# Storing the attention residual x1 from the scalar engine's DMA queue instead of the sync engine's, with the sync queue's loads reordered around it

A Trainium2 kernel in raw Bass, reviewed for correctness before it was run.

## The reference

~~~python
import numpy as np
import jax
import jax.numpy as jnp
def _softmax(x, axis=-1):
    return jax.nn.softmax(x, axis=axis)
def _gelu(x):
    return jax.nn.gelu(x, approximate=True)
def _silu(x):
    return jax.nn.silu(x)
def _sigmoid(x):
    return jax.nn.sigmoid(x)
def _layernorm(x, axis=-1, eps=1e-05):
    m = jnp.mean(x, axis=axis, keepdims=True)
    v = jnp.var(x, axis=axis, keepdims=True)
    return (x - m) / jnp.sqrt(v + eps)
def _scatter_add(tgt, idx, src, axis=0):
    return tgt.at[idx].add(src)
def _segment_sum(src, seg, n):
    return jax.ops.segment_sum(src, seg, n)
kernel_name = 'mk_adaln_d1_jaxref_r8_7d505d'
def setup_inputs(seed: int=0):
    np.random.seed(seed)
    _w = jnp.asarray
    def _L0_attn_setup():
        import jax, jax.numpy as jnp
        import numpy as np
        BATCH = 2
        SEQLEN = 512
        D_MODEL = 128
        EXPAND = 2
        D_STATE = 128
        HEADDIM = 64
        D_CONV = 4
        NGROUPS = 1
        D_INNER = EXPAND * D_MODEL
        NHEADS = D_INNER // HEADDIM
        CONV_DIM = D_INNER + 2 * NGROUPS * D_STATE
        D_IN_PROJ = 2 * D_INNER + 2 * NGROUPS * D_STATE + NHEADS
        EPS = 1e-05
        def _mamba2_forward(X, W_in, conv_w, conv_b, dt_bias, A_log, D, norm_w, W_out):
            b, l, _ = X.shape
            zxbcdt = jnp.einsum('bld,ed->ble', X, W_in)
            z = zxbcdt[..., :D_INNER]
            xBC = zxbcdt[..., D_INNER:D_INNER + CONV_DIM]
            dt = zxbcdt[..., D_INNER + CONV_DIM:]
            xBC_t = jnp.transpose(xBC, (0, 2, 1))
            conv = jax.lax.conv_general_dilated(xBC_t, conv_w[:, None, :], window_strides=(1,), padding=[(D_CONV - 1, 0)], feature_group_count=CONV_DIM, dimension_numbers=('NCH', 'OIH', 'NCH'))
            xBC = jax.nn.silu(jnp.transpose(conv + conv_b[None, :, None], (0, 2, 1)))
            x = xBC[..., :D_INNER].reshape(b, l, NHEADS, HEADDIM)
            Bm = xBC[..., D_INNER:D_INNER + D_STATE]
            Cm = xBC[..., D_INNER + D_STATE:]
            dt = jax.nn.softplus(dt + dt_bias)
            A = -jnp.exp(A_log)
            dA = jnp.exp(dt * A)
            def step(h, inp):
                dA_t, dtx_t, B_t, C_t = inp
                h = h * dA_t[:, :, None, None] + dtx_t[..., None] * B_t[:, None, None, :]
                y = jnp.einsum('bhpn,bn->bhp', h, C_t)
                return (h, y)
            dtx = dt[..., None] * x
            h0 = jnp.zeros((b, NHEADS, HEADDIM, D_STATE), X.dtype)
            xs = (jnp.transpose(dA, (1, 0, 2)), jnp.transpose(dtx, (1, 0, 2, 3)), jnp.transpose(Bm, (1, 0, 2)), jnp.transpose(Cm, (1, 0, 2)))
            _, ys = jax.lax.scan(step, h0, xs)
            y = jnp.transpose(ys, (1, 0, 2, 3)) + D[None, None, :, None] * x
            y = y.reshape(b, l, D_INNER)
            y = y * jax.nn.silu(z)
            y = y * jax.lax.rsqrt(jnp.mean(jnp.square(y), axis=-1, keepdims=True) + EPS) * norm_w
            return jnp.einsum('ble,de->bld', y, W_out)
        key = jax.random.key(seed)
        ks = jax.random.split(key, 8)
        s = 0.02
        return {'X': jax.random.normal(ks[0], (BATCH, SEQLEN, D_MODEL), jnp.float32), 'W_in': jax.random.normal(ks[1], (D_IN_PROJ, D_MODEL), jnp.float32) * s, 'conv_w': jax.random.normal(ks[2], (CONV_DIM, D_CONV), jnp.float32) * 0.2, 'conv_b': jnp.zeros((CONV_DIM,), jnp.float32), 'dt_bias': jax.random.uniform(ks[3], (NHEADS,), jnp.float32) * 0.1, 'A_log': jnp.log(jax.random.uniform(ks[4], (NHEADS,), jnp.float32, minval=1.0, maxval=16.0)), 'D': jnp.ones((NHEADS,), jnp.float32), 'norm_w': jnp.ones((D_INNER,), jnp.float32), 'W_out': jax.random.normal(ks[5], (D_MODEL, D_INNER), jnp.float32) * s}
    _L0_attn_in = _L0_attn_setup()
    def _L0_ffn_setup():
        import jax, jax.numpy as jnp
        import numpy as np
        B, S, H, DFF, E, K = (2, 256, 128, 256, 8, 2)
        def _moe(x, Wg, W1, b1, W2, b2, W3, b3):
            Bm, Sm, Hm = x.shape
            xt = x.reshape(-1, Hm)
            gout = xt @ Wg.T
            topv, topi = jax.lax.top_k(gout, K)
            w = jax.nn.softmax(topv, axis=-1)
            comb = jnp.einsum('tke,tk->te', jax.nn.one_hot(topi, E, dtype=x.dtype), w)
            g = jnp.einsum('th,efh->etf', xt, W1) + b1[:, None, :]
            v = jnp.einsum('th,efh->etf', xt, W2) + b2[:, None, :]
            h = jax.nn.silu(g) * v
            eo = jnp.einsum('etf,ehf->eth', h, W3) + b3[:, None, :]
            out = jnp.einsum('eth,te->th', eo, comb)
            return out.reshape(Bm, Sm, Hm)
        key = jax.random.key(seed)
        ks = jax.random.split(key, 8)
        sc_h = 1.0 / np.sqrt(H)
        sc_f = 1.0 / np.sqrt(DFF)
        x = jax.random.normal(ks[0], (B, S, H), dtype=jnp.float32)
        Wg = jax.random.uniform(ks[1], (E, H), jnp.float32, -sc_h, sc_h)
        W1 = jax.random.uniform(ks[2], (E, DFF, H), jnp.float32, -sc_h, sc_h)
        b1 = jax.random.uniform(ks[3], (E, DFF), jnp.float32, -sc_h, sc_h)
        W2 = jax.random.uniform(ks[4], (E, DFF, H), jnp.float32, -sc_h, sc_h)
        b2 = jax.random.uniform(ks[5], (E, DFF), jnp.float32, -sc_h, sc_h)
        W3 = jax.random.uniform(ks[6], (E, H, DFF), jnp.float32, -sc_f, sc_f)
        b3 = jax.random.uniform(ks[7], (E, H), jnp.float32, -sc_f, sc_f)
        return {'x': x, 'Wg': Wg, 'W1': W1, 'b1': b1, 'W2': W2, 'b2': b2, 'W3': W3, 'b3': b3}
    _L0_ffn_in = _L0_ffn_setup()
    _L0_c = _w((lambda *s: np.random.randn(*s).astype(np.float32) * 0.05)(16, 128))
    _L0_wmod = _w((lambda *s: np.random.randn(*s).astype(np.float32) * 0.05)(128, 6 * 128) * 128 ** (-0.5))
    _d = {'L0_attn_X': _L0_attn_in['X'], 'L0_attn_W_in': _L0_attn_in['W_in'], 'L0_attn_conv_w': _L0_attn_in['conv_w'], 'L0_attn_conv_b': _L0_attn_in['conv_b'], 'L0_attn_dt_bias': _L0_attn_in['dt_bias'], 'L0_attn_A_log': _L0_attn_in['A_log'], 'L0_attn_D': _L0_attn_in['D'], 'L0_attn_norm_w': _L0_attn_in['norm_w'], 'L0_attn_W_out': _L0_attn_in['W_out'], 'L0_ffn_Wg': _L0_ffn_in['Wg'], 'L0_ffn_W1': _L0_ffn_in['W1'], 'L0_ffn_b1': _L0_ffn_in['b1'], 'L0_ffn_W2': _L0_ffn_in['W2'], 'L0_ffn_b2': _L0_ffn_in['b2'], 'L0_ffn_W3': _L0_ffn_in['W3'], 'L0_ffn_b3': _L0_ffn_in['b3'], 'L0_c': _L0_c, 'L0_wmod': _L0_wmod}
    _x0 = _d['L0_attn_X']
    _d['L0_attn_X'] = jax.random.normal(jax.random.fold_in(jax.random.key(seed), 1), (16, 512, 128), dtype=_x0.dtype)
    del _x0
    return _d
def reference(L0_attn_X, L0_attn_W_in, L0_attn_conv_w, L0_attn_conv_b, L0_attn_dt_bias, L0_attn_A_log, L0_attn_D, L0_attn_norm_w, L0_attn_W_out, L0_ffn_Wg, L0_ffn_W1, L0_ffn_b1, L0_ffn_W2, L0_ffn_b2, L0_ffn_W3, L0_ffn_b3, L0_c, L0_wmod):
    def _L0_attn_ref(X, W_in, conv_w, conv_b, dt_bias, A_log, D, norm_w, W_out):
        import jax, jax.numpy as jnp
        import numpy as np
        BATCH = 2
        SEQLEN = 512
        D_MODEL = 128
        EXPAND = 2
        D_STATE = 128
        HEADDIM = 64
        D_CONV = 4
        NGROUPS = 1
        D_INNER = EXPAND * D_MODEL
        NHEADS = D_INNER // HEADDIM
        CONV_DIM = D_INNER + 2 * NGROUPS * D_STATE
        D_IN_PROJ = 2 * D_INNER + 2 * NGROUPS * D_STATE + NHEADS
        EPS = 1e-05
        def _mamba2_forward(X, W_in, conv_w, conv_b, dt_bias, A_log, D, norm_w, W_out):
            b, l, _ = X.shape
            zxbcdt = jnp.einsum('bld,ed->ble', X, W_in)
            z = zxbcdt[..., :D_INNER]
            xBC = zxbcdt[..., D_INNER:D_INNER + CONV_DIM]
            dt = zxbcdt[..., D_INNER + CONV_DIM:]
            xBC_t = jnp.transpose(xBC, (0, 2, 1))
            conv = jax.lax.conv_general_dilated(xBC_t, conv_w[:, None, :], window_strides=(1,), padding=[(D_CONV - 1, 0)], feature_group_count=CONV_DIM, dimension_numbers=('NCH', 'OIH', 'NCH'))
            xBC = jax.nn.silu(jnp.transpose(conv + conv_b[None, :, None], (0, 2, 1)))
            x = xBC[..., :D_INNER].reshape(b, l, NHEADS, HEADDIM)
            Bm = xBC[..., D_INNER:D_INNER + D_STATE]
            Cm = xBC[..., D_INNER + D_STATE:]
            dt = jax.nn.softplus(dt + dt_bias)
            A = -jnp.exp(A_log)
            dA = jnp.exp(dt * A)
            def step(h, inp):
                dA_t, dtx_t, B_t, C_t = inp
                h = h * dA_t[:, :, None, None] + dtx_t[..., None] * B_t[:, None, None, :]
                y = jnp.einsum('bhpn,bn->bhp', h, C_t)
                return (h, y)
            dtx = dt[..., None] * x
            h0 = jnp.zeros((b, NHEADS, HEADDIM, D_STATE), X.dtype)
            xs = (jnp.transpose(dA, (1, 0, 2)), jnp.transpose(dtx, (1, 0, 2, 3)), jnp.transpose(Bm, (1, 0, 2)), jnp.transpose(Cm, (1, 0, 2)))
            _, ys = jax.lax.scan(step, h0, xs)
            y = jnp.transpose(ys, (1, 0, 2, 3)) + D[None, None, :, None] * x
            y = y.reshape(b, l, D_INNER)
            y = y * jax.nn.silu(z)
            y = y * jax.lax.rsqrt(jnp.mean(jnp.square(y), axis=-1, keepdims=True) + EPS) * norm_w
            return jnp.einsum('ble,de->bld', y, W_out)
        return _mamba2_forward(X, W_in, conv_w, conv_b, dt_bias, A_log, D, norm_w, W_out)
    def _L0_ffn_ref(x, Wg, W1, b1, W2, b2, W3, b3):
        import jax, jax.numpy as jnp
        import numpy as np
        B, S, H, DFF, E, K = (2, 256, 128, 256, 8, 2)
        def _moe(x, Wg, W1, b1, W2, b2, W3, b3):
            Bm, Sm, Hm = x.shape
            xt = x.reshape(-1, Hm)
            gout = xt @ Wg.T
            topv, topi = jax.lax.top_k(gout, K)
            w = jax.nn.softmax(topv, axis=-1)
            comb = jnp.einsum('tke,tk->te', jax.nn.one_hot(topi, E, dtype=x.dtype), w)
            g = jnp.einsum('th,efh->etf', xt, W1) + b1[:, None, :]
            v = jnp.einsum('th,efh->etf', xt, W2) + b2[:, None, :]
            h = jax.nn.silu(g) * v
            eo = jnp.einsum('etf,ehf->eth', h, W3) + b3[:, None, :]
            out = jnp.einsum('eth,te->th', eo, comb)
            return out.reshape(Bm, Sm, Hm)
        return _moe(x, Wg, W1, b1, W2, b2, W3, b3)
    x = L0_attn_X
    mod = (_silu(L0_c) @ L0_wmod).reshape(L0_c.shape[0], 6, 1, -1)
    sa, ca, ga, sb, cb, gb = (mod[:, 0], mod[:, 1], mod[:, 2], mod[:, 3], mod[:, 4], mod[:, 5])
    ga = (2 * (ga >= 0) - 1) * jnp.maximum(jnp.abs(ga), 0.25)
    gb = (2 * (gb >= 0) - 1) * jnp.maximum(jnp.abs(gb), 0.25)
    h = _layernorm(x, axis=-1) * (1 + ca) + sa
    x = x + ga * _L0_attn_ref(h, L0_attn_W_in, L0_attn_conv_w, L0_attn_conv_b, L0_attn_dt_bias, L0_attn_A_log, L0_attn_D, L0_attn_norm_w, L0_attn_W_out)
    h = _layernorm(x, axis=-1) * (1 + cb) + sb
    x = x + gb * _L0_ffn_ref(h, L0_ffn_Wg, L0_ffn_W1, L0_ffn_b1, L0_ffn_W2, L0_ffn_b2, L0_ffn_W3, L0_ffn_b3)
    return x
_drawn_inputs = setup_inputs
def setup_inputs(seed=0):
    import zlib
    import numpy as np
    out = dict(_drawn_inputs(seed))
    spreads = {'L0_attn_conv_b': (0.0, 0.1), 'L0_attn_D': (1.0, 0.6), 'L0_attn_norm_w': (1.0, 0.6)}
    factors = {'L0_attn_dt_bias': 45.532,
     'L0_attn_A_log': 8.0,
     'L0_ffn_Wg': 3.195,
     'L0_ffn_W1': 3.07,
     'L0_ffn_b1': 8.0,
     'L0_ffn_W2': 2.99,
     'L0_ffn_b2': 8.0,
     'L0_ffn_W3': 2.973,
     'L0_ffn_b3': 8.0}
    for name, (base, spread) in spreads.items():
        noise = np.random.default_rng([zlib.crc32(name.encode()), seed]).standard_normal(out[name].shape)
        drawn = base * np.exp(spread * noise) if base else spread * noise
        out[name] = jnp.asarray(drawn.astype(out[name].dtype))
    for name, factor in factors.items():
        out[name] = (out[name] * factor).astype(out[name].dtype)
    return out
~~~

## The kernel before

This version passed the check below.

Parts that the change does not touch are left out, as marked.

~~~python
import math
from contextlib import ExitStack
import concourse.bass as bass
from concourse import mybir
ALU = mybir.AluOpType
ACT = mybir.ActivationFunctionType
AX = mybir.AxisListType
F32 = mybir.dt.float32
F32R = mybir.dt.float32r
BF16 = mybir.dt.bfloat16
U32 = mybir.dt.uint32
I32 = mybir.dt.int32
P = 128
B = 16
L = 512
C = L // P
D = 128
DI = 256
NH = 4
HD = DI // NH
NCT = 4
KC = 4
E = 8
FT = 2
EPS = 1e-5
SA, CA, GA, SB, CB, GB = range(6)
NP = B // 2
J = 2 * C
CS = C * 2 * NH
TR = 256
NTOK = B * L
PT = 2 * 2 * L // TR
LAG = E - 1
NTILES = NP * PT + LAG
FIRST = TR
REGION = 18432
KT = NTOK // TR + 1
DUMP = E * REGION + FIRST
XR = 3
WR, XSR = 4, 7
DOWN = 2 * FT * P
B12 = DOWN + FT * D
WT = B12 + 2 * FT
BR = 32
PAY = 2 * D + 2
LAST = NTILES - (PT * (NP - 1) - LAG)
TABLE = (("ident", P), ("upto", P), ("after", P), ("before", P), ("expo", J), ("experts", E), ("conv_w", NCT * KC),
# ... lines 48 to 50 left out
NTABLE = sum(n for _, n in TABLE)
def program(nc, d):
    ctx = ExitStack()
    with ctx:
        def sb(name, shape, dt=F32):
            return ctx.enter_context(nc.sbuf_tensor(name, shape, dt))
        def bank(name, n=1):
            return ctx.enter_context(nc.psum_tensor(name, [P, 512] if n == 1 else [P, n, 512], F32))
        def sem(name):
            return ctx.enter_context(nc.semaphore(name))
# ... lines 61 to 77 left out
        dt_bias, a_log, ct, wg, wdt = part["dt_bias"], part["a_log"], part["ct"], part["wg"], part["wdt"]
        x = sb("x", [P, XR, J, D])
        touch = sb("touch", [P, 4])
        stats = sb("stats", [P, J, 6])
# ... lines 82 to 179 left out
        wmod = mda[:, 1, 0:6, :]
        FX, FG, FV = bank("FX"), bank("FG"), bank("FV")
        YA, YB, S = bank("YA"), bank("YB"), bank("S")
        T = bank("T", 2)
        consts_in, win_in = sem("consts_in"), sem("win_in")
        s_vec, s_act = sem("setup_vector_step"), sem("setup_scalar_step")
        s_cs, s_mod, s_modt = sem("silu_c_ready"), sem("mod_psum"), sem("mod_ready")
        const_ready = sem("constants_ready")
        gate_psum, gate_step, gates_out = sem("gate_psum"), sem("gate_step"), sem("gates_stored")
        zero_ready, dump_set = sem("zero_ready"), sem("dump_rows_set")
        x_in = [sem(f"x_in{k}") for k in range(XR)]
        gate_a_in, gate_b_in = (sem("gate_a_in0"), sem("gate_a_in1")), (sem("gate_b_in0"), sem("gate_b_in1"))
        vec_step = sem("vector_step")
        norm1_var, norm1_rstd, norm1_shift = sem("norm1_var"), sem("norm1_rstd"), sem("norm1_shift")
        xn_ready, xt_all, h_ready = sem("xn_ready"), sem("xn_turned"), sem("h_ready")
        dt_psum, dt_taken, neg_abs_ready, exp_neg_ready, da_ready = (sem("dt_psum"), sem("dt_taken"), sem("neg_abs_ready"),
                                                                     sem("exp_neg_ready"), sem("da_ready"))
        in_psum, tap0, tapped, silued = sem("in_psum"), sem("tap0"), sem("tapped"), sem("silued")
        z_psum, z_ready = sem("z_psum"), sem("z_ready")
        mda_ready, seg_psum, decayed, fade_ready = sem("mda_ready"), sem("seg_psum"), sem("decayed"), sem("fade_ready")
        edge_psum, edge_ready = sem("edge_psum"), sem("edge_ready")
        g_psum, gm_ready, mixed = sem("g_psum"), sem("gm_ready"), sem("mixed")
        tok_psum, tok_ready = sem("tok_psum"), sem("tok_ready")
        xdt_ready, xdecay_ready, xskip_ready = sem("xdt_ready"), sem("xdecay_ready"), sem("xskip_ready")
        sn_psum, state_ready = sem("sn_psum"), sem("state_ready")
        ya_psum, yb_psum, ya_taken, yb_taken, y_ready = (sem("ya_psum"), sem("yb_psum"), sem("ya_taken"), sem("yb_taken"),
                                                         sem("y_ready"))
        sq_ready, yt_psum, yt_ready, out_psum = sem("sq_ready"), sem("yt_psum"), sem("yt_ready"), sem("out_psum")
        wo_ready, ms_ready, rstdy_ready, x1_ready = sem("wo_ready"), sem("ms_ready"), sem("rstdy_ready"), sem("x1_ready")
        norm2_var, norm2_rstd, norm2_shift = sem("norm2_var"), sem("norm2_rstd"), sem("norm2_shift")
        xn2_ready, h2_psum, h2_ready = sem("xn2_ready"), sem("h2_psum"), sem("h2_ready")
        h2tok_psum, h2tok_ready = sem("h2tok_psum"), sem("h2tok_ready")
        logit_psum, logit_taken, gap_ready, tanh_ready = (sem("logit_psum"), sem("logit_taken"), sem("gap_ready"),
                                                          sem("tanh_ready"))
        hots_ready, pos_psum, pos_taken, pos_ready = sem("hots_ready"), sem("pos_psum"), sem("pos_taken"), sem("pos_ready")
        turns_ready = sem("turns_ready")
        scattered, pads_ready, pads_set = sem("scattered"), sem("pads_ready"), sem("pads_set")
        payload_ready, second_ready, seq_ready = sem("payload_ready"), sem("second_weight_ready"), sem("seq_ready")
        wt_in = [sem(f"wt_in{k}") for k in range(WR)]
        b3_in, sel_ready = sem("b3_in"), sem("sel_ready")
        xs_in = [sem(f"xs_in{k}") for k in range(XSR)]
        xt_psum, xt_ready = sem("xt_psum"), sem("xt_ready")
        ug_psum, uv_psum, sg_ready, hid_ready = sem("ug_psum"), sem("uv_psum"), sem("sg_ready"), sem("hid_ready")
        o_psum, ro_ready, added = sem("o_psum"), sem("ro_ready"), (sem("added_even"), sem("added_odd"))
        x1_stored, pad_set = sem("x1_stored"), sem("pad_set")
        def wait(eng, s, v):
            if v > 0:
                eng.wait_ge(s, v)
        def wide(ap, n):
            return ap.unsqueeze(2).to_broadcast([P, ap.shape[1], n])
        def is_pair(p):
            return 0 <= p < NP
        def is_tile(t):
            return 0 <= t < NTILES
        def landed(eng, t):
            if t >= 0:
                eng.wait_ge(added[t % 2], 32 * (t // 2 + 1))
        def pair_of_tile(t):
            return min((t + LAG) // PT, NP - 1)
        block = ctx.enter_context(nc.Block())
        @block.sync
        def _(sp_):
            xv = d["x"].rearrange("b (c p) m -> p b c m", p=P)
            ov = d["out"][0:NTOK, :].rearrange("(b c p) m -> p b c m", p=P, c=C)
            def load_x(p):
                sp_.dma_start(x[:, p % XR, :, :].rearrange("p (k c) m -> p k c m", k=2),
                              xv[:, 2 * p:2 * p + 2, :, :]).then_inc(x_in[p % XR], 16)
            def reload_x(p):
                if p >= XR:
                    sp_.wait_ge(x1_stored, 16 * (p - XR + 1))
                    sp_.wait_ge(xn2_ready, p - XR + 1)
                    load_x(p)
            def store_x1(p):
                sp_.wait_ge(x1_ready, p + 1)
                sp_.dma_start(ov[:, 2 * p:2 * p + 2, :, :],
                              x[:, p % XR, :, :].rearrange("p (k c) m -> p k c m", k=2)).then_inc(x1_stored, 16)
            def load_gates(p):
                wait(sp_, wo_ready, p - 1)
                sp_.dma_start(gate_a[:, p % 2, :, :],
                              d["gates"][2 * p:2 * p + 2, 0:D].partition_broadcast(P)).then_inc(gate_a_in[p % 2], 16)
                wait(sp_, payload_ready, p - 1)
                sp_.dma_start(gate_b[:, p % 2, :, :],
                              d["gates"][2 * p:2 * p + 2, D:2 * D].partition_broadcast(P)).then_inc(gate_b_in[p % 2], 16)
            def load_weights(t):
                sp_.wait_ge(seq_ready, pair_of_tile(t) + 1)
                wait(sp_, o_psum, t - WR + 1)
                e = sp_.value_load(tile_e[0:1, t:t + 1], min_val=0, max_val=E - 1)
                sp_.dma_start(wt[:, t % WR, :], d["wt"][bass.ds(e, 1), :, :].rearrange("o p n -> p (o n)")).then_inc(wt_in[t % WR], 16)
            def set_pads_of(e):
                r = sp_.value_load(pad_row[0:1, e:e + 1], min_val=0, max_val=DUMP)
                sp_.dma_start(d["rows"][bass.ds(r, TR), :].rearrange("(c p) m -> p c m", p=P), pad[:, :, :]).then_inc(pads_set, 16)
            def load_rows(t):
                p = pair_of_tile(t)
                sp_.wait_ge(seq_ready, p + 1)
                if t == 0:
                    sp_.wait_ge(dump_set, 32)
                if t == NTILES - LAST:
                    sp_.wait_ge(pads_ready, 1)
                    for e in range(E):
                        set_pads_of(e)
                if t >= NTILES - LAST:
                    sp_.wait_ge(pads_set, 16 * E)
                sp_.wait_ge(scattered, 16 * 2 * J * (p + 1))
                landed(sp_, t - XSR)
                r = sp_.value_load(tile_row[0:1, t:t + 1], min_val=0, max_val=DUMP + TR)
                sp_.dma_start(xs[:, t % XSR, :, :], d["rows"][bass.ds(r, TR), :].rearrange("(c p) m -> p c m", p=P)).then_inc(xs_in[t % XSR], 16)
            load_x(0)
            for dst, src in ((table[:, :], "table"), (wmod, "wmod"), (wout, "wout")):
                sp_.dma_start(dst, d[src]).then_inc(consts_in, 16)
            load_x(1)
            sp_.wait_ge(gate_step, 4)
            sp_.dma_start(d["gates"], gate_all).then_inc(gates_out, 16)
            load_x(2)
            sp_.dma_start(b3_rows, d["b3"]).then_inc(b3_in, 16)
            sp_.wait_ge(zero_ready, 1)
            sp_.wait_ge(pad_set, 1)
            sp_.dma_start(d["out"][NTOK:NTOK + 3 * TR, :].rearrange("(c p) m -> p c m", p=P),
                          zero[:, :].unsqueeze(1).to_broadcast([P, 6, D])).then_inc(dump_set, 16)
            sp_.dma_start(d["rows"][DUMP:DUMP + 2 * TR, :].rearrange("(c p) m -> p c m", p=P), dump_rows).then_inc(dump_set, 16)
            sp_.wait_ge(gates_out, 16)
            for i in range(-3, 12):
                if is_pair(i):
                    load_gates(i)
                if is_tile(PT * i - 21):
                    load_rows(PT * i - 21)
                if is_tile(PT * i - 20):
                    load_rows(PT * i - 20)
                if is_tile(PT * i - 22):
                    load_weights(PT * i - 22)
                if is_tile(PT * i - 21):
                    load_weights(PT * i - 21)
                if is_tile(PT * i - 19):
                    load_rows(PT * i - 19)
                if is_tile(PT * i - 20):
                    load_weights(PT * i - 20)
                if is_tile(PT * i - 19):
                    load_weights(PT * i - 19)
                if is_tile(PT * i - 18):
                    load_rows(PT * i - 18)
                if is_tile(PT * i - 17):
                    load_rows(PT * i - 17)
                if is_tile(PT * i - 18):
                    load_weights(PT * i - 18)
                if is_pair(i):
                    store_x1(i)
                if is_tile(PT * i - 16):
                    load_rows(PT * i - 16)
                if is_tile(PT * i - 17):
                    load_weights(PT * i - 17)
                if is_pair(i + 3):
                    reload_x(i + 3)
                if is_tile(PT * i - 16):
                    load_weights(PT * i - 16)
                if is_tile(PT * i - 15):
                    load_rows(PT * i - 15)
                if is_tile(PT * i - 14):
                    load_rows(PT * i - 14)
                if is_tile(PT * i - 15):
                    load_weights(PT * i - 15)
            sp_.wait_ge(x1_stored, 16 * NP)
            sp_.wait_ge(dump_set, 32)
            landed(sp_, NTILES - 2)
            landed(sp_, NTILES - 1)
        @block.gpsimd
        def _(pool):
            pool.dma_start(win[:, :], d["win"]).then_inc(win_in, 16)
            nc.gpsimd.memset(pad[:, :, 0:PAY - 1], 0.0)
            nc.gpsimd.memset(dump_rows[:, :, 0:PAY - 1], 0.0)
            nc.gpsimd.memset(zero[:, :], 0.0).then_inc(zero_ready, 1)
            pool.wait_ge(const_ready, 1)
            def power(dst, src):
                return nc.gpsimd.tensor_tensor(out=dst[:, :], in0=src[:, :], in1=expo[:, :], op=ALU.pow)
            def power_norm1(p):
                pool.wait_ge(norm1_var, p + 1)
                wait(pool, xn_ready, p)
                power(rstd1, var1).then_inc(norm1_rstd, 1)
            def power_norm2(p):
                pool.wait_ge(norm2_var, p + 1)
                wait(pool, xn2_ready, p)
                power(rstd2, var2).then_inc(norm2_rstd, 1)
            def power_y(p):
                pool.wait_ge(ms_ready, p + 1)
                wait(pool, x1_ready, p)
                power(rstdy, ms).then_inc(rstdy_ready, 1)
            def weight_by_dt(p, c):
                wait(pool, tok_ready, C * p + c + 1)
                wait(pool, da_ready, p + 1)
                wait(pool, ya_psum, C * p + c - 1)
                nc.gpsimd.tensor_tensor(out=xdt[:, c % 2, :, :].rearrange("p k (h d) -> p k h d", h=NH),
                                        in0=tok[:, c, :, 0:DI].rearrange("p k (h d) -> p k h d", h=NH),
                                        in1=dt[:, c * J:(c + 1) * J].rearrange("p (k h) -> p k h", k=2).unsqueeze(3).to_broadcast([P, 2, NH, HD]),
                                        op=ALU.mult).then_inc(xdt_ready, 1)
            def weight_by_decay(p, c):
                wait(pool, xdt_ready, C * p + c + 1)
                wait(pool, fade_ready, p + 1)
                wait(pool, sn_psum, (C - 1) * p + (0, -1, 1)[c])
                nc.gpsimd.tensor_tensor(out=xdecay[:, c % 2, :, :].rearrange("p k (h d) -> p (k h) d", h=NH),
                                        in0=xdt[:, c % 2, :, :].rearrange("p k (h d) -> p (k h) d", h=NH),
                                        in1=wide(fade[:, c * J:(c + 1) * J], HD),
                                        op=ALU.mult).then_inc(xdecay_ready, 1)
            def masked_da(f, c):
                pool.wait_ge(da_ready, f + 1)
                wait(pool, seg_psum, J * (f - 1) + 2 * c + 2)
                nc.gpsimd.tensor_tensor(out=mda[:, c, :, :], in0=upto[:, :].unsqueeze(1).to_broadcast([P, 2 * NH, P]),
                                        in1=wide(da[:, c * J:(c + 1) * J], P), op=ALU.mult).then_inc(mda_ready, 1)
            def scatter(p, q):
                pool.wait_ge(payload_ready, p + 1)
                pool.wait_ge(pos_ready, p + 1)
                if q >= C:
                    pool.wait_ge(second_ready, p + 1)
                k, j = divmod(2 * q, J)
                for n in (j, j + 1):
                    pool.indirect_dma_start(d["rows"], bass.IndirectOffsetOnAxis(ap=pos[:, k, n:n + 1], axis=0),
                                            payload[:, n, :], None).then_inc(scattered, 16)
            def second_weight(p):
                pool.wait_ge(scattered, 16 * 2 * J * p + 16 * J)
                nc.gpsimd.tensor_copy(payload[:, :, 2 * D], wtop[:, 1, :]).then_inc(second_ready, 1)
            turn_reg = pool.alloc_register("turn_even"), pool.alloc_register("turn_odd")
            def add_out(t):
# ... lines 399 to 403 left out
                else:
# ... lines 405 to 413 left out
                    pool.reg_add(turn_reg[(n + 1) % 2], after_it, 32)
                pool.wait_ge(x1_stored, 16 * (pair_of_tile(t) + 1))
                pool.wait_ge(xs_in[t % XSR], 16 * (t // XSR + 1))
                pool.wait_ge(ro_ready, t + 1)
# ... lines 418 to 443 left out
                    masked_da(i + 1, 0)
                    masked_da(i + 1, 1)
                if is_pair(i - 1):
                    scatter(i - 1, 0)
                    scatter(i - 1, 1)
                if is_tile(PT * i - 23):
                    add_out(PT * i - 23)
                if is_pair(i - 1):
                    scatter(i - 1, 2)
                    scatter(i - 1, 3)
                if is_pair(i + 1):
                    masked_da(i + 1, 2)
                if is_tile(PT * i - 22):
                    add_out(PT * i - 22)
                if is_pair(i + 1):
                    masked_da(i + 1, 3)
                if is_pair(i - 1):
                    second_weight(i - 1)
                    scatter(i - 1, 4)
                if is_tile(PT * i - 21):
                    add_out(PT * i - 21)
                if is_pair(i):
                    power_y(i)
                if is_pair(i - 1):
                    scatter(i - 1, 5)
                if is_tile(PT * i - 20):
                    add_out(PT * i - 20)
                if is_pair(i + 1):
                    weight_by_dt(i + 1, 0)
                if is_pair(i):
                    power_norm2(i)
                if is_pair(i - 1):
                    scatter(i - 1, 6)
                if is_pair(i + 1):
                    weight_by_decay(i + 1, 0)
        @block.scalar
        def _(act):
            act.wait_ge(consts_in, 16 * 3)
            nc.scalar.activation(exp_a[:, :], a_log, ACT.Exp).then_inc(s_act, 1)
            nc.scalar.activation(cs[:, :], ct[:, :], ACT.Silu).then_inc(s_cs, 1)
            def modulations():
                act.wait_ge(s_mod, 1)
                for r in (SA, SB):
                    nc.scalar.activation(mod[:, r, :], FG[:, r * B:(r + 1) * B], ACT.Copy)
                for r in (CA, CB):
                    last = nc.scalar.activation(mod[:, r, :], FG[:, r * B:(r + 1) * B], ACT.Copy, bias=1.0)
                last.then_inc(s_modt, 1)
                act.wait_ge(s_modt, 1)
            def normalise(dst, src, rstd, shift):
                for j in range(J):
                    last = nc.scalar.activation(dst[:, j, :], src[:, j, :], ACT.Identity, bias=shift[:, j:j + 1],
                                                scale=rstd[:, j:j + 1])
                return last
            def modulate(dst, r_shift, r_scale, p):
                for k in range(2):
                    b = 2 * p + k
                    last = nc.scalar.activation(dst[:, k * L:(k + 1) * L], T[:, k, :], ACT.Identity,
                                                bias=mod[:, r_shift, b:b + 1], scale=mod[:, r_scale, b:b + 1])
                return last
            def normalise1(p):
                act.wait_ge(norm1_shift, p + 1)
                wait(act, xt_all, p)
                normalise(xn, x[:, p % XR, :, :], rstd1, shift1).then_inc(xn_ready, 1)
            def normalise2(p):
                act.wait_ge(norm2_shift, p + 1)
                wait(act, h2_psum, p)
                normalise(xn2, x[:, p % XR, :, :], rstd2, shift2).then_inc(xn2_ready, 1)
            def modulate1(p):
                act.wait_ge(xt_all, p + 1)
                wait(act, in_psum, 2 * NCT * p)
                wait(act, z_psum, 4 * p)
                wait(act, dt_psum, p)
                modulate(h, SA, CA, p).then_inc(h_ready, 1)
            def modulate2(p):
                act.wait_ge(h2_psum, p + 1)
                wait(act, h2tok_psum, p)
                wait(act, logit_psum, p)
                modulate(h2, SB, CB, p).then_inc(h2_ready, 1)
            def take_tokens(p, c):
                act.wait_ge(tok_psum, C * p + c + 1)
                wait(act, xdt_ready, C * (p - 1) + c + 1)
                wait(act, xskip_ready, C * (p - 1) + c + 1)
                wait(act, sn_psum, (C - 1) * (p - 1) + min(c + 1, C - 1))
                nc.scalar.activation(tok[:, c, :, :], T[:, :, 0:DI + P], ACT.Copy).then_inc(tok_ready, 1)
            def weight_by_d(p, c):
                act.wait_ge(tok_ready, C * p + c + 1)
                wait(act, y_ready, C * p + c - 1)
                for hh in range(NH):
                    e = slice(hh * HD, (hh + 1) * HD)
                    last = nc.scalar.activation(xskip[:, c % 2, :, e], tok[:, c, :, e], ACT.Copy, scale=d_row[:, hh:hh + 1])
                last.then_inc(xskip_ready, 1)
            def squares(p, c):
                act.wait_ge(y_ready, C * p + c + 1)
                wait(act, sq_ready, C * p + c)
                wait(act, ms_ready, p)
                for k in range(2):
                    last = nc.scalar.activation(square[:, k, :], y[:, c % 2, k, :], ACT.Square,
                                                accum_out=ss[:, k * C + c:k * C + c + 1])
                last.then_inc(sq_ready, 1)
            def take_yt(p, c):
                act.wait_ge(yt_psum, C * p + c + 1)
                wait(act, out_psum, p)
                nc.scalar.activation(yt[:, c, :, :].rearrange("p k e -> p (k e)"), S[:, :], ACT.Copy).then_inc(yt_ready, 1)
            def conv_first(f, n):
                t, k = n // 2, n % 2
                act.wait_ge(in_psum, 2 * NCT * f + n + 1)
                if t <= 2:
                    wait(act, tok_psum, C * f)
                if t >= 2:
                    wait(act, g_psum, f)
                if t == 3:
                    wait(act, yb_psum, (C - 1) * f)
                nc.scalar.activation(xbc[:, t, k, :], T[:, k, :], ACT.Identity, bias=conv_b[:, t:t + 1],
                                     scale=conv_w[:, t * KC + KC - 1:t * KC + KC]).then_inc(tap0, 1)
            def conv_silu(f, t):
                act.wait_ge(tapped, 2 * NCT * f + 2 * t + 2)
                nc.scalar.activation(xbc[:, t, :, :], xbc[:, t, :, :], ACT.Silu).then_inc(silued, 1)
            def z_silu(f, m):
                act.wait_ge(z_psum, 4 * f + m + 1)
                if f == 0 and m == 0:
                    act.wait_ge(gates_out, 16)
                wait(act, y_ready, C * (f - 1) + 2 + 2 * (m % 2))
                nc.scalar.activation(zs[:, 2 * m:2 * m + 2, :].rearrange("p c e -> p (c e)"), (YA, YB)[m % 2][:, :],
                                     ACT.Silu).then_inc(z_ready, 1)
            def edge_exp(f):
                act.wait_ge(edge_psum, f + 1)
                wait(act, yb_taken, (C - 1) * f)
# ... lines 571 to 609 left out
            for i in range(-2, 13):
# ... lines 611 to 652 left out
                if is_tile(PT * i - 21):
                    expert_silu(PT * i - 21)
                if is_pair(i):
                    take_yt(i, 1)
                if is_pair(i + 1):
                    conv_first(i + 1, 4)
                    conv_silu(i + 1, 1)
                    conv_first(i + 1, 5)
                if is_pair(i):
                    weight_by_d(i, 3)
                if is_pair(i + 1):
                    z_silu(i + 1, 0)
                if is_pair(i):
                    squares(i, 1)
                if is_tile(PT * i - 20):
                    expert_silu(PT * i - 20)
                if is_tile(PT * i - 19):
                    expert_input(PT * i - 19)
                if is_pair(i):
                    squares(i, 2)
                    take_yt(i, 2)
                if is_pair(i + 1):
                    conv_first(i + 1, 6)
                    conv_silu(i + 1, 2)
                    conv_first(i + 1, 7)
                if is_pair(i):
                    squares(i, 3)
                if is_pair(i + 1):
                    z_silu(i + 1, 1)
                if is_pair(i):
                    take_yt(i, 3)
                if is_pair(i + 1):
                    z_silu(i + 1, 2)
                if is_tile(PT * i - 19):
                    expert_silu(PT * i - 19)
                if is_pair(i + 1):
                    z_silu(i + 1, 3)
                    conv_silu(i + 1, 3)
                if is_pair(i + 2):
                    modulate1(i + 2)
                if is_pair(i + 1):
                    decay_exp(i + 1, 0)
                    decay_exp(i + 1, 1)
                    decay_exp(i + 1, 2)
                if is_tile(PT * i - 18):
                    expert_input(PT * i - 18)
                if is_pair(i + 1):
                    decay_exp(i + 1, 3)
                    edge_exp(i + 1)
                    decay_exp(i + 1, 4)
                    take_tokens(i + 1, 0)
                    decay_exp(i + 1, 5)
                    decay_exp(i + 1, 6)
                if is_tile(PT * i - 17):
                    expert_input(PT * i - 17)
                if is_pair(i + 1):
                    weight_by_d(i + 1, 0)
                    decay_exp(i + 1, 7)
                if is_tile(PT * i - 18):
                    expert_silu(PT * i - 18)
                if is_pair(i + 1):
                    take_tokens(i + 1, 1)
                if is_pair(i):
                    normalise2(i)
                if is_pair(i + 1):
                    take_tokens(i + 1, 2)
                    take_tokens(i + 1, 3)
        @block.vector
        def _(vec):
            count = [0]
            def link(ins):
                count[0] += 1
                ins.then_inc(vec_step, 1)
                vec.wait_ge(vec_step, count[0])
            def constants():
                vec.wait_ge(consts_in, 16 * 3)
                nc.vector.tensor_copy(before_r[:, :], before)
                nc.vector.tensor_scalar(ones_r[:, :], upto, 0.0, 1.0, ALU.mult, ALU.add)
                for k in range(2):
                    nc.vector.tensor_scalar(woutn[:, k, :], wout[:, k, :], norm_w[:, k:k + 1], None, ALU.mult)
                vec.wait_ge(s_act, 1)
                nc.vector.tensor_scalar(nega[:, :], exp_a[:, :], -1.0, None, ALU.mult).then_inc(const_ready, 1)
            def gate_values():
                vec.wait_ge(gate_psum, 1)
                nc.vector.tensor_scalar(gate_sign, FV[0:B, 0:2 * D], 0.0, 2.0, ALU.is_ge, ALU.mult).then_inc(gate_step, 1)
                vec.wait_ge(gate_step, 1)
                nc.vector.scalar_tensor_tensor(out=gate_raw, in0=gate_sign, scalar=-1.0, in1=FV[0:B, 0:2 * D],
                                               op0=ALU.add, op1=ALU.mult).then_inc(gate_step, 1)
                vec.wait_ge(gate_step, 2)
                nc.vector.tensor_scalar(gate_size, gate_raw, 0.25, None, ALU.max).then_inc(gate_step, 1)
                vec.wait_ge(gate_step, 3)
                nc.vector.scalar_tensor_tensor(out=gate_all, in0=gate_sign, scalar=-1.0, in1=gate_size,
                                               op0=ALU.add, op1=ALU.mult).then_inc(gate_step, 1)
            def moments(src, mean2, var, done):
                for j in range(J):
                    last = nc.vector.bn_stats(stats[:, j, :], src[:, j, :])
                link(last)
                nc.vector.tensor_tensor(out=mean2[:, :], in0=stats[:, :, 1], in1=stats[:, :, 4], op=ALU.add)
                nc.vector.tensor_tensor(out=apart[:, :], in0=stats[:, :, 1], in1=stats[:, :, 4], op=ALU.subtract)
                link(nc.vector.tensor_tensor(out=within[:, :], in0=stats[:, :, 2], in1=stats[:, :, 5], op=ALU.add))
                nc.vector.scalar_tensor_tensor(out=apart[:, :], in0=apart[:, :], scalar=0.25, in1=apart[:, :], op0=ALU.mult, op1=ALU.mult)
                link(nc.vector.tensor_scalar(within[:, :], within[:, :], 1.0 / D, EPS, ALU.mult, ALU.add))
                nc.vector.tensor_tensor(out=var[:, :], in0=within[:, :], in1=apart[:, :], op=ALU.add).then_inc(done, 1)
            def moments1(p):
                vec.wait_ge(x_in[p % XR], 16 * (p // XR + 1))
                moments(x[:, p % XR, :, :], mv1, var1, norm1_var)
            def moments2(p):
                moments(x[:, p % XR, :, :], mv2, var2, norm2_var)
            def shift_norm1(p):
                vec.wait_ge(norm1_rstd, p + 1)
                wait(vec, xn_ready, p)
                nc.vector.scalar_tensor_tensor(out=shift1[:, :], in0=mv1[:, :], scalar=-0.5, in1=rstd1[:, :],
                                               op0=ALU.mult, op1=ALU.mult).then_inc(norm1_shift, 1)
            def shift_norm2(p):
                vec.wait_ge(norm2_rstd, p + 1)
                wait(vec, xn2_ready, p)
                nc.vector.scalar_tensor_tensor(out=shift2[:, :], in0=mv2[:, :], scalar=-0.5, in1=rstd2[:, :],
                                               op0=ALU.mult, op1=ALU.mult).then_inc(norm2_shift, 1)
            def softplus_exponent(f):
                vec.wait_ge(dt_psum, f + 1)
                nc.vector.tensor_tensor(out=raw[:, :], in0=S[:, 0:CS], in1=dt_bias, op=ALU.add).then_inc(dt_taken, 1)
                vec.wait_ge(dt_taken, f + 1)
                wait(vec, exp_neg_ready, f)
                nc.vector.scalar_tensor_tensor(out=neg_abs[:, :], in0=raw[:, :], scalar=-1.0, in1=raw[:, :],
                                               op0=ALU.mult, op1=ALU.min).then_inc(neg_abs_ready, 1)
            def softplus_rest(f):
                vec.wait_ge(exp_neg_ready, f + 1)
# ... lines 780 to 875 left out
            def residual(p):
                vec.wait_ge(rstdy_ready, p + 1)
                vec.wait_ge(out_psum, p + 1)
                for j in range(J):
                    last = nc.vector.scalar_tensor_tensor(out=x[:, p % XR, j, :], in0=T[:, j // C, (j % C) * D:(j % C + 1) * D],
                                                          scalar=rstdy[:, j:j + 1], in1=x[:, p % XR, j, :],
                                                          op0=ALU.mult, op1=ALU.add)
                last.then_inc(x1_ready, 1)
                vec.wait_ge(x1_ready, p + 1)
            def take_logits(p):
                vec.wait_ge(logit_psum, p + 1)
# ... lines 887 to 904 left out
            def set_pad_rows():
                nc.vector.tensor_copy(dump_rows[:, :, PAY - 1].bitcast(U32), part["dump_token"])
                for k in range(2):
                    last = nc.vector.tensor_scalar(pad[:, k, PAY - 1:PAY].bitcast(U32), part["pad"][:, k:k + 1], float(NTOK), None, ALU.add)
                last.then_inc(pad_set, 1)
                nc.vector.tensor_scalar(clash[:, 0:1], part["region"][:, 0:1], 0.0, 1.0, ALU.mult, ALU.add)
# ... lines 911 to 1139 left out
        def _(pe):
# ... lines 1141 to 1263 left out
            def project_out(p):
# ... lines 1265 to 1273 left out
                last.then_inc(out_psum, 1)
                back["T0"] = back["T1"] = (x1_ready, p + 1)
            def turn_norm2(p):
                take("T0")
# ... lines 1278 to 1479 left out
def kernel(**inputs):
# ... lines 1481 to 1487 left out
    part = {
# ... lines 1489 to 1497 left out
        "dt_bias": to(np.tile(g["dt_bias"], 2 * C), P),
        "a_log": to(np.tile(g["A_log"], 2 * C), P),
# ... lines 1500 to 1509 left out
        "dump_from": to(DUMP + np.arange(NTILES - LAST, NTILES) % 2 * TR, P).astype(f32),
        "dump_token": (NTOK + TR + np.arange(4) * P + np.arange(P)[:, None]).astype(f32),
        "b3_expert": np.where(np.arange(P) < 3 * E, np.arange(P) // 3, -1).astype(f32)[:, None],
        "b3_rest": -np.stack([np.arange(P) % 3 > 0, np.arange(P) % 3 > 1], 1).astype(f32),
# ... lines 1514 to 1529 left out
    aps = {k: nc.dram_tensor(f"in_{k}", v.shape, mybir.dt.from_np(v.dtype), kind="ExternalInput").ap() for k, v in data.items()}
    aps["gates"] = nc.dram_tensor("gates", (B, 2 * D), F32, kind="Internal").ap()
    aps["rows"] = nc.dram_tensor("rows", (DUMP + 2 * TR, PAY), F32, kind="Internal").ap()
    aps["out"] = nc.dram_tensor("out", (NTOK + 3 * TR, D), F32, kind="ExternalOutput").ap()
    program(nc, aps)
    r = launch(nc, [{f"in_{k}": v for k, v in data.items()}], core_ids=[0])
    return r.results[0]["out"][:NTOK].reshape(B, L, D)
~~~

## The change

The store of x1 to `out` moves from the sync engine to the scalar engine and is issued just before `normalise2(i)`, where the scalar engine must have x1 finished anyway. The sync engine then no longer stalls on `x1_ready` in the middle of its trip, so row and weight loads for the experts go out sooner. `load_weights(PT * i - 16)` also moves ahead of `reload_x(i + 3)`, so that the reload's long wait does not hold back a weight load.

~~~diff
--- before.py
+++ after.py
@@ -239,21 +239,16 @@
         block = ctx.enter_context(nc.Block())
         @block.sync
         def _(sp_):
             xv = d["x"].rearrange("b (c p) m -> p b c m", p=P)
-            ov = d["out"][0:NTOK, :].rearrange("(b c p) m -> p b c m", p=P, c=C)
             def load_x(p):
                 sp_.dma_start(x[:, p % XR, :, :].rearrange("p (k c) m -> p k c m", k=2),
                               xv[:, 2 * p:2 * p + 2, :, :]).then_inc(x_in[p % XR], 16)
             def reload_x(p):
                 if p >= XR:
                     sp_.wait_ge(x1_stored, 16 * (p - XR + 1))
                     sp_.wait_ge(xn2_ready, p - XR + 1)
                     load_x(p)
-            def store_x1(p):
-                sp_.wait_ge(x1_ready, p + 1)
-                sp_.dma_start(ov[:, 2 * p:2 * p + 2, :, :],
-                              x[:, p % XR, :, :].rearrange("p (k c) m -> p k c m", k=2)).then_inc(x1_stored, 16)
             def load_gates(p):
                 wait(sp_, wo_ready, p - 1)
                 sp_.dma_start(gate_a[:, p % 2, :, :],
                               d["gates"][2 * p:2 * p + 2, 0:D].partition_broadcast(P)).then_inc(gate_a_in[p % 2], 16)
@@ -319,18 +314,16 @@
                 if is_tile(PT * i - 17):
                     load_rows(PT * i - 17)
                 if is_tile(PT * i - 18):
                     load_weights(PT * i - 18)
-                if is_pair(i):
-                    store_x1(i)
                 if is_tile(PT * i - 16):
                     load_rows(PT * i - 16)
                 if is_tile(PT * i - 17):
                     load_weights(PT * i - 17)
+                if is_tile(PT * i - 16):
+                    load_weights(PT * i - 16)
                 if is_pair(i + 3):
                     reload_x(i + 3)
-                if is_tile(PT * i - 16):
-                    load_weights(PT * i - 16)
                 if is_tile(PT * i - 15):
                     load_rows(PT * i - 15)
                 if is_tile(PT * i - 14):
                     load_rows(PT * i - 14)
@@ -503,8 +496,13 @@
             def normalise1(p):
                 act.wait_ge(norm1_shift, p + 1)
                 wait(act, xt_all, p)
                 normalise(xn, x[:, p % XR, :, :], rstd1, shift1).then_inc(xn_ready, 1)
+            ov = d["out"][0:NTOK, :].rearrange("(b c p) m -> p b c m", p=P, c=C)
+            def store_x1(p):
+                act.wait_ge(x1_ready, p + 1)
+                act.dma_start(ov[:, 2 * p:2 * p + 2, :, :],
+                              x[:, p % XR, :, :].rearrange("p (k c) m -> p k c m", k=2)).then_inc(x1_stored, 16)
             def normalise2(p):
                 act.wait_ge(norm2_shift, p + 1)
                 wait(act, h2_psum, p)
                 normalise(xn2, x[:, p % XR, :, :], rstd2, shift2).then_inc(xn2_ready, 1)
@@ -712,8 +710,9 @@
                     expert_silu(PT * i - 18)
                 if is_pair(i + 1):
                     take_tokens(i + 1, 1)
                 if is_pair(i):
+                    store_x1(i)
                     normalise2(i)
                 if is_pair(i + 1):
                     take_tokens(i + 1, 2)
                     take_tokens(i + 1, 3)
~~~

## The check

The check is the build for the chip, then a run in the instruction-level simulator with its race detector on. The run must end, and the outputs must be finite and agree with the reference within bounds. The ways it can end:

A. it passes
B. a data race: two accesses to the same memory (SBUF, PSUM or DRAM) that nothing orders, a PSUM bank conflict among them
C. a semaphore race: a wait that different increments can meet, or an increment or clear that is not ordered with a wait and can change what the wait sees
D. deadlock or hang: instructions wait on each other for ever, whether the build finds the cycle, the simulator stops, or the run times out
E. NaN or inf turns up in an output or on the way
F. wrong values: finite, but they differ from the reference by more than the check allows
G. a read of memory that was never written or still holds another tile's data, or an access out of bounds
H. the build refuses the kernel: no space, an operand or instruction that the hardware rules do not allow, or a check of the builder such as low-precision accumulation
I. the chip stops the program with an error

## The review, before the run

**Store data.** `x[:, p % XR]` is written by the vector engine in `residual`. The last of its eight instructions increments `x1_ready`. The moved store keeps `act.wait_ge(x1_ready, p + 1)` and the same source and destination patterns. `normalise2`, issued next, only reads x. The next writer of the slot is `reload_x(p + 3)`, which still waits `x1_stored` at 16·(p+1) and `xn2_ready` at p+1. The slot cannot be overwritten under the store or under the normalisation.

**Accumulation into `out`.** `add_out(t)` waits `x1_stored` at 16·(pair_of_tile(t)+1). For p ≥ 1 the first tile of pair p is 8p−7, in Pool trip p+2. The dump rows lie above NTOK and are disjoint from the store.

**Counts.** The scalar loop runs -2..12 and guards with `is_pair(i)`, so there are eight stores and 128 increments. The sync engine's closing wait is 16·8 = 128. No store remains on the sync engine, so nothing counts twice. The removed `ov` had no other use in the sync block.

**Sharing `x1_stored` (least trusted).** The Trainium skill's "DMA: Bandwidth & Descriptors" warns that two DMAs in flight on one semaphore can fill each other's counts. Previously the sync engine waited for store i in `reload_x(i+3)` before issuing store i+1.

- For i ≤ 4 the order survives indirectly. `reload_x(i+3)` precedes `load_gates(i+1)` on the sync engine. That load feeds the gated output weights, hence `out_psum`, `residual(i+1)` and `x1_ready` at i+2, which store i+1 needs.
- For stores 5, 6 and 7 no reload exists. `power_y(6)` follows `add_out(27)`, which covers pair 4 only, so stores 5 and 6 may overlap while Pool later waits for 96.
- The old code had the same overlap, on one queue in issue order, and it passed. All `x1_stored` increments still come from one queue in one order.

**Deadlock through the scalar engine.** The new wait adds no requirement. `normalise2(i)` already waits `norm2_shift`, which follows `moments2(i)` and therefore `residual(i)`. `reload_x(i+3)` already needed `xn2_ready` at i+1, which comes after the new store position. Pool reaches trip i+2 only after `scatter(i, ·)` in trip i+1. That scatter needs pair i's payload and positions, which need `normalise2(i)`. So store i has been issued before any `add_out` waits for it.

**Deadlock through the sync reorder.** `load_weights(8i−16)` waits `o_psum` at 8i−19, and now holds back `reload_x(i+3)`. On Pool, `power_norm2(i)` follows `add_out(8i−20)`, which waits `ro_ready` at 8i−19 and so already needs that expert output. The reload's own wait on `xn2_ready` at i+1 therefore implied this `o_psum` value. Its `seq_ready` condition equals that of the preceding `load_rows(8i−16)`. No new cycle appears.

**Loads that may now run earlier.** Each has its own guard:
- `load_rows(t)` waits `landed(sp_, t - XSR)`, so the xs slot's previous indirect add has finished.
- `load_weights(t)` waits `o_psum` at t−3, so tile t−4 has been consumed before its weight slot is refilled.
- `load_gates(6)` and `load_gates(7)` lose the indirect `x1_ready` protection, but `wo_ready` and `payload_ready` at p−1 cover the slot's previous pair p−2.
- The `wt_in`, `xs_in` and gate semaphores are raised again only after those guards, so an older wait cannot be met by a newer load.

**Rules and numerics.** The store is a plain float32 copy from SBUF to HBM. The skill's DMA page allows plain copies from either SP or ACT. No cast, PSUM operand or arithmetic changes. No unwritten memory becomes readable, since x1 is complete at the wait.

Chances: A 0.91, B 0.02, C 0.03, D 0.02, E 0.002, F 0.01, G 0.003, H 0.003, I 0.002.

Forecast: A.

## The result

The version failed with a semaphore race.

~~~text
SemaphoreRace: Pool (I-3764) waits for semaphore $213 x1_stored >= 96, which can be met by Activation (I-5960) (incremented it to 96) and also by Activation (I-6205) (incremented it to 112): on hardware the wait may pass after either.
~~~

## The repair

A later version passed the same check. Against the failing version:

~~~diff
--- before.py
+++ after.py
@@ -494,18 +494,19 @@
                                                 bias=mod[:, r_shift, b:b + 1], scale=mod[:, r_scale, b:b + 1])
                 return last
             def normalise1(p):
                 act.wait_ge(norm1_shift, p + 1)
                 wait(act, xt_all, p)
                 normalise(xn, x[:, p % XR, :, :], rstd1, shift1).then_inc(xn_ready, 1)
             ov = d["out"][0:NTOK, :].rearrange("(b c p) m -> p b c m", p=P, c=C)
             def store_x1(p):
                 act.wait_ge(x1_ready, p + 1)
+                wait(act, x1_stored, 16 * p)
                 act.dma_start(ov[:, 2 * p:2 * p + 2, :, :],
                               x[:, p % XR, :, :].rearrange("p (k c) m -> p k c m", k=2)).then_inc(x1_stored, 16)
             def normalise2(p):
                 act.wait_ge(norm2_shift, p + 1)
                 wait(act, h2_psum, p)
                 normalise(xn2, x[:, p % XR, :, :], rstd2, shift2).then_inc(xn2_ready, 1)
             def modulate1(p):
                 act.wait_ge(xt_all, p + 1)
                 wait(act, in_psum, 2 * NCT * p)
~~~

## Why

**The fault.** All eight stores of x1 count on one semaphore: `store_x1(p)` ends with `.then_inc(x1_stored, 16)`. Pool's `add_out(t)` waits with `pool.wait_ge(x1_stored, 16 * (pair_of_tile(t) + 1))`. That wait means "stores 0 to p have landed" only if store p+1 cannot add to the count before store p is complete. The failing version has no such order between the last stores.

**The arithmetic of the message.** The value 96 is 16·6, so the waiter belongs to pair 5. By `min((t + LAG) // PT, NP - 1)` that is one of tiles 33 to 40. The increment to 96 is store 5 and the increment to 112 is store 6. With stores 0 to 4 landed the count is 80. Sixteen increments from stores 5 and 6 together then meet the wait, whichever store they come from.

**Why 5 and 6 are the first pair reported.** For i from 0 to 4, trip i of the sync engine runs `reload_x(i + 3)`, which waits `x1_stored` at 16·(i+1). Only later does `load_gates(i + 1)` run, on which store i+1 depends through the gated output weights. `reload_x(8)` does not exist, so nothing shown waits for 96 before store 6. `store_x1(6)` in the scalar engine waits only for `x1_ready` at 7. `power_y(6)` is behind `add_out(27)`, which needs only 80.

Pool's own wait does not separate the stores either. `add_out(33)` stands in Pool trip 7, after `scatter(6, 0)`, which needs pair 6's payload. Store 6 stands before `normalise2(6)` in the scalar engine, so both stores have been issued by then.

**Why the old placement passed.** The likely reason is the traffic on the sync engine's queue. After store 5, trip 5 issued `load_rows(24)`, `load_rows(25)` and `load_rows(26)` on that queue. In trip 6, ahead of store 6, `load_weights(30)` waited `o_psum` at 30−4+1 = 27. If `o_psum` counts one per tile, tile 26's rows had then been loaded, by a transfer queued behind store 5. If later completions on a queue imply earlier ones, store 5 was complete before store 6 was issued. On the scalar engine no other DMA is shown between the two stores.

**The repair.** `wait(act, x1_stored, 16 * p)` holds store p until stores 0 to p−1 have counted in full. Store 6 now waits for 96, so only store 5 can bring the count there. Store 7 waits for 112 in the same way. This is a cure: the overlap of the two stores is gone. For p ≤ 5 the wait repeats an order that the reloads already give. It adds no visible cycle, since an issued store needs nothing more from the scalar engine.

The repaired version keeps the store on the scalar engine, its place before `normalise2`, and `load_weights(PT * i - 16)` ahead of `reload_x(i + 3)`. It passes, so the check finds no fault in these.

**Not settled.** How the checker orders DMAs of one queue is not shown, and some lines of the engines are left out. The account of the old pass is therefore an inference. A wait for p ≥ 6 only should suffice (not run).

## On a chip

Yes in principle: the Trainium skill's "DMA: Bandwidth & Descriptors" says that a DMA's 16 increments come from engines that finish independently, so two DMAs in flight on one semaphore can meet a wait before the first has landed. Pool could then start adding expert output to pair 5's rows of `out` while store 5 is still writing them, and some of those additions could be lost. By the code the two stores lie about a trip apart, so it may be rare; no chip run is shown.

## The review in hindsight

The review named the cause and chose another letter. It found that "stores 5 and 6 may overlap while Pool later waits for 96", which is the tool's message, and it quoted the skill's rule against exactly that.

It then closed the suspicion with "The old code had the same overlap, on one queue in issue order, and it passed." That was assumed. The order of the old sync loop was never walked from store 5 to store 6. The walk shows `load_rows(24)` to `load_rows(26)` queued behind store 5, and `load_weights(30)` waiting `o_psum` at 27 before store 6. If `o_psum` counts one per tile, the old store had later traffic of its own queue, already consumed, between it and the next store. The scalar engine's program shows nothing of the kind.

The next sentence, "All `x1_stored` increments still come from one queue in one order", does not help either. By the rule the review had just cited, issue order on one queue does not stop a later DMA's increments from filling an earlier one's count. The rest of the review, on deadlock and on reuse of x, agrees with the repaired version, which keeps those parts and passes.

## What to carry to other kernels

When a DMA moves to another engine's queue, look at each semaphore that several of its transfers share: where a wait stands for the count up to transfer k, find what has made transfer k complete before transfer k+1 is issued. Check the last trips separately, because a wait that gave this order, such as the one in `reload_x`, can stop before the loop does. A pass of the version before is no proof that an overlap is harmless, as the old queue's other traffic may have supplied the order that the check saw. A wait by the issuing engine on the same semaphore, for the full count of all its earlier transfers, before the next transfer gives that order; check that the wait closes no cycle.
